# A change to a kernel

A Trainium2 kernel in raw Bass. Each change is traced through the code before it is run; then its result is given, and at the end why.

## The inputs

From the reference program:

~~~python
kernel_name = 'mk_seq_preln_d2_jaxref_r8_07df1a'
~~~

The reference program's inputs, by name, type and shape:

~~~text
L0_attn_x: float32 [4, 1024, 256]
L0_attn_W_Q: float32 [256, 256]
L0_attn_W_K: float32 [256, 256]
L0_attn_W_V: float32 [256, 256]
L0_attn_W_O: float32 [256, 256]
L0_ffn_gate_w: float32 [32, 256]
L0_ffn_gate_bias: float32 [32]
L0_ffn_fc1_w: float32 [128, 256]
L0_ffn_fc2_w: float32 [256, 128]
L0_ffn_w1: float32 [32, 128, 128]
L0_ffn_w2: float32 [32, 128, 128]
L0_ffn_shared_up_w: float32 [512, 256]
L0_ffn_shared_down_w: float32 [256, 512]
L1_attn_slope_rate: float32 [16, 1, 1]
L1_attn_w_qkv: float32 [256, 6144]
L1_attn_w_gate: float32 [256, 2048]
L1_attn_w_out: float32 [2048, 256]
L1_attn_rms_weight: float32 [2048]
L1_ffn_gate_weight: float32 [128, 256]
L1_ffn_gate_up_proj: float32 [48, 192, 256]
L1_ffn_down_proj: float32 [48, 256, 96]
L1_ffn_old_to_new: int32 [128]
~~~

## The kernel

This version passes the check below. Parts that the changes do not touch are left out, as marked.

~~~python
import itertools
from contextlib import ExitStack
import concourse.bass as bass
from concourse import mybir
F32 = mybir.dt.float32
F32R = mybir.dt.float32r
BF16 = mybir.dt.bfloat16
U32 = mybir.dt.uint32
I32 = mybir.dt.int32
ALU = mybir.AluOpType
ACT = mybir.ActivationFunctionType
AX = mybir.AxisListType
P = 128
D = 256
KD = D // P
BATCH, SEQ = 4, 1024
# ... lines 17 to 19 left out
CHUNKS = T // CHUNK
# ... lines 21 to 23 left out
def done(step):
    return step + 1 + CREDIT
class Phase:
# ... lines 27 to 35 left out
    def sb(self, name, shape, dt=F32):
        return self.ctx.enter_context(self.nc.sbuf_tensor(f"{self.name}_{name}", shape, dt))
    def ps(self, name, shape, dt=F32):
        return self.ctx.enter_context(self.nc.psum_tensor(f"{self.name}_{name}", shape, dt))
# ... lines 40 to 73 left out
def attention_inputs_phase(nc, a, x, X, raw, q_parts, k_parts, v_rows, QR, KR, V, ident, identb, mask_q):
    R, G8 = 2 * KD, CHUNKS
    with Phase(nc, "inp") as ph:
        WH = ph.sb("WH", [P, KD, 3, D], F32R)
# ... lines 78 to 84 left out
        XH = ph.sb("XH", [P, 2, KD, CHUNK], F32R)
# ... lines 86 to 109 left out
        def _(sp):
# ... lines 111 to 118 left out
            for g in range(CHUNKS):
                for r, (w, m) in enumerate(HALVES):
# ... lines 121 to 128 left out
                    if 0 <= k < NLOAD:
                        to, source = first_unit[k]
# ... lines 131 to 161 left out
        def _(act):
            act.preload_act_table(ACT.Sqrt)
            def roots(g):
                act.wait_ge(var_ready, g + 1)
                nc.scalar.activation(std[:, cols_of(g)], std[:, cols_of(g)], ACT.Sqrt).then_inc(std_ready, 1)
            def make_rows(g):
                if g >= 2:
                    act.wait_ge(transposed, g - 1)
                act.wait_ge(scale_ready, g + 1)
                for j, t in enumerate(tiles_of(g)):
                    ins = nc.scalar.activation(rows[:, g % 2, j, :], X[:, t, :], ACT.Identity,
                                               bias=shift[:, t:t + 1], scale=rstd[:, t:t + 1])
                ins.then_inc(rows_ready, 1)
# ... lines 175 to 223 left out
        def _(dve):
            def variances(g):
                if g % (XN // TPC) == 0:
                    dve.wait_ge(x_in[g // (XN // TPC)], 16)
                for t in tiles_of(g):
                    nc.vector.bn_stats(stats[:, t, :], X[:, t, :]).then_inc(stats_ready, 1)
                dve.wait_ge(stats_ready, (g + 1) * TPC)
                for t in tiles_of(g):
                    nc.vector.bn_aggr(mv[:, t, :], stats[:, t, :]).then_inc(mv_ready, 1)
                dve.wait_ge(mv_ready, (g + 1) * TPC)
                nc.vector.tensor_scalar(std[:, cols_of(g)], mv[:, cols_of(g), 1], 1.0e-5, None, ALU.add)\
                    .then_inc(var_ready, 1)
            def scales(g):
                dve.wait_ge(std_ready, g + 1)
                nc.vector.reciprocal(rstd[:, cols_of(g)], std[:, cols_of(g)]).then_inc(rstd_ready, 1)
                dve.wait_ge(rstd_ready, g + 1)
                nc.vector.scalar_tensor_tensor(shift[:, cols_of(g)], mv[:, cols_of(g), 0], -1.0, rstd[:, cols_of(g)],
                                               ALU.mult, ALU.mult).then_inc(scale_ready, 1)
# ... lines 242 to 245 left out
            def remainder(g, r):
# ... lines 247 to 250 left out
                nc.vector.tensor_tensor(rest[:, r], PQ[:, r], parts[:, r, 0], ALU.subtract).then_inc(rest_ready, 1)
                if r % 2 == 0:
                    nc.vector.tensor_tensor(parts[:, r, 1], PQ[:, r], parts[:, r, 0], ALU.subtract).then_inc(mid_dve, 1)
# ... lines 254 to 257 left out
            dve.wait_ge(wh_ready, 1)
            nc.vector.tensor_tensor(WL[:], raw[:], WH[:].bitcast(F32), ALU.subtract).then_inc(wl_ready, 1)
# ... lines 260 to 315 left out
def score_phase(nc, q_parts, k_parts, v_rows, max_rows, QR, KR, V, AO, ident, identb, mask_q, slope, decays, kdec,
# ... lines 317 to 356 left out
        kind, part = word[0], [int(x) for x in word[1:].split(".") if x]
# ... lines 358 to 360 left out
    with Phase(nc, "score") as ph:
# ... lines 362 to 392 left out
        def _(sp):
            sp.sem_inc(m_out, 16)
            def load(n):
                for to, source in unit_loads(n, q_parts, k_parts, v_rows, QR, KR, V):
                    sp.dma_start(to, source).then_inc(loaded[n % SLOTS], 16)
# ... lines 398 to 421 left out
        def _(pool):
# ... lines 423 to 439 left out
            def max_parts(n):
# ... lines 441 to 449 left out
                nc.gpsimd.tensor_tensor(mrest[:], mx[:], mparts[:, :, 0, :], ALU.subtract).then_inc(mr1, 1)
                nc.gpsimd.tensor_tensor(mparts[:, :, 1, :], mx[:], mparts[:, :, 0, :], ALU.subtract).then_inc(mm, 1)
# ... lines 452 to 473 left out
        def _(pe):
# ... lines 475 to 513 left out
            def values(n, s):
                half, g = STEPS[s]
                u, st = n % SLOTS, n * NSTEPS + s
                if g == 0:
                    pe.wait_ge(act_o, done(2 * n + half - 1))
                pe.wait_ge(act_p, done(n * NS + (s + 1) * HG - 1))
                if CUTS[s]:
                    pe.wait_ge(pool_cut, done(n * NCUTS + sum(CUTS[:s + 1]) - 1))
                items, _ = layout(half, GROUPS[half][g])
                last = s == LAST_OF[half]
                for j, (kt, q0, nq, at) in enumerate(items):
                    for h in range(HG):
                        ins = nc.tensor.matmul(PV[VW * h:VW * (h + 1), q0:q0 + nq], V[:, u, kt, h, :],
                                               PR[:, st % BUFS, h, at:at + nq], start=(g == 0 and j == 0),
                                               stop=(last and j == len(items) - 1), skip_group_check=True)
                ins.then_inc(pe_pv, 1)
# ... lines 530 to 558 left out
        def _(act):
# ... lines 560 to 569 left out
            def copy_out(n, half):
                act.wait_ge(pe_ot, done(2 * n + half - 1))
                act.wait_ge(pe_pv, done(n * NSTEPS + LAST_OF[half]))
                nc.scalar.activation(OS[:], PV[:], ACT.Copy).then_inc(act_o, 1)
            def max_row(n):
                act.wait_ge(m_tr, done(n))
                act.wait_ge(m_out, (n + 1) * 16)
                nc.scalar.activation(mrow[:], TRB[0:TERMS * HG, :], ACT.Copy).then_inc(m_row, 1)
# ... lines 578 to 634 left out
def attention_layer(nc, a, x, X, held, ident, decays, kdec, bdec):
# ... lines 636 to 639 left out
    with ExitStack() as c:
# ... lines 641 to 645 left out
        with nc.sbuf_tensor("A_w_qkv", [P, KD, 3, D], F32) as raw:
# ... lines 647 to 651 left out
EXPERTS, LAT, INTER, SHARED = 32, 128, 128, 512
# ... lines 653 to 655 left out
NW = LAT + SHARED
def front_phase(nc, a, AO, X, LH, LL, first_w, roots, ident, out, odd, rows):
    E, G, N = EXPERTS, GROUPS_E, PER_GROUP
# ... lines 659 to 662 left out
    with Phase(nc, "front") as ph:
# ... lines 664 to 667 left out
        WH = ph.sb("WH", [P, KD, NW], F32R)
# ... lines 669 to 683 left out
        XH = ph.sb("XH", [P, 2, KD, CHUNK], F32R)
# ... lines 685 to 712 left out
        HP = ph.ps("HP", [P, 3, CHUNK])
# ... lines 714 to 719 left out
        (pe_a, act_ah, dve_al, pe_p, dve_p, stats_ready, mv_ready, var_ready, std_ready, rstd_ready, scale_ready,
         lines_ready, pe_n, act_xh, dve_xl, pe_l, act_lh, dve_ll, pe_h, act_r, act_su, pe_s, dve_s) = ph.sems(
# ... lines 722 to 732 left out
        def _(sp):
# ... lines 734 to 740 left out
            for to, source in first_w:
                sp.dma_start(to, source).then_inc(first_in, 16)
# ... lines 743 to 750 left out
            for c in range(CHUNKS):
                sp.wait_ge(act_ro, c + 1)
                sp.dma_start(roots[c], rootT[:, c % 2]).then_inc(stored[c % 2], 16)
# ... lines 754 to 758 left out
        def _(pool):
            nc.gpsimd.memset(zero[:], 0.0).then_inc(zeroed, 1)
            pool.wait_ge(gh_ready, 1)
            nc.gpsimd.tensor_tensor(GL[:], wg[:], GH[:].bitcast(F32), ALU.subtract).then_inc(gl_ready, 1)
            pool.wait_ge(wh_ready, 1)
            nc.gpsimd.tensor_tensor(WL[:], wu[:], WH[:].bitcast(F32), ALU.subtract).then_inc(wl_ready, 1)
        @block.tensor
        def _(pe):
            def attended(g):
                if g >= 1:
                    pe.wait_ge(dve_al, g)
                if g >= 2:
                    pe.wait_ge(dve_xl, g - 1)
# ... lines 772 to 776 left out
            def normalised(g):
                pe.wait_ge(lines_ready, g + 1)
                pe.wait_ge(dve_al, min(g + 2, CHUNKS))
                if g >= 1:
                    pe.wait_ge(dve_xl, g)
# ... lines 782 to 810 left out
            def gates(g):
                pe.wait_ge(dve_xl, g + 1)
                pe.wait_ge(gl_ready, 1)
                if g >= 1:
                    pe.wait_ge(dve_ll, g)
                product(2, (GH, GL), 0, E, g).then_inc(pe_g, 1)
            def latent(g):
                pe.wait_ge(wl_ready, 1)
                pe.wait_ge(act_sig, g + 1)
                product(2, (WH, WL), 0, P, g).then_inc(pe_l, 1)
            def inner(g, s):
# ... lines 822 to 824 left out
                product(s % 2, (WH, WL), LAT + s * P, P, g).then_inc(pe_h, 1)
# ... lines 826 to 887 left out
        def _(act):
            def attended(g):
# ... lines 890 to 892 left out
                nc.scalar.activation(AH_[:], TR[:], ACT.Copy).then_inc(act_ah, 1)
            def latent_high(g):
                act.wait_ge(pe_l, g + 1)
                nc.scalar.activation(LH[:, g * CHUNK:(g + 1) * CHUNK], HP[:, 2], ACT.Copy).then_inc(act_lh, 1)
# ... lines 897 to 904 left out
            def high(g):
                act.wait_ge(pe_n, g + 1)
                if g >= 2:
                    act.wait_ge(pe_h, (g - 1) * SB)
                nc.scalar.activation(XH[:, g % 2], TR[:], ACT.Copy).then_inc(act_xh, 1)
# ... lines 910 to 914 left out
            def normalise(g):
                act.wait_ge(var_ready, g + 1)
                nc.scalar.activation(std[:], std[:], ACT.Sqrt).then_inc(std_ready, 1)
            def make_lines(g):
                act.wait_ge(scale_ready, g + 1)
# ... lines 920 to 925 left out
            def score_copy(g):
# ... lines 927 to 929 left out
                nc.scalar.activation(scores[:, g // 2 % 2, g % 2 * TPC:(g % 2 + 1) * TPC, :],
                                     RT[:, 0:TPC * E].rearrange("p (t e) -> p t e", e=E), ACT.Copy).then_inc(act_sc, 1)
            def square_roots(b):
                act.wait_ge(positive, b + 1)
                nc.scalar.activation(root[:], root[:], ACT.Sqrt).then_inc(rooted, 1)
            def root_copy(c):
# ... lines 936 to 938 left out
                nc.scalar.activation(rootT[:, c % 2], RT[0:E, :], ACT.Copy).then_inc(act_ro, 1)
            act.wait_ge(wo_in, 16)
            nc.scalar.activation(WOH[:], wo[:], ACT.Copy).then_inc(woh_ready, 1)
            for i in range(STEPS):
# ... lines 943 to 948 left out
                if i == 0:
                    act.wait_ge(wg_in, 16)
                    nc.scalar.activation(GH[:], wg[:], ACT.Copy).then_inc(gh_ready, 1)
                    act.wait_ge(wu_in, 32)
                    nc.scalar.activation(WH[:], wu[:], ACT.Copy).then_inc(wh_ready, 1)
# ... lines 954 to 978 left out
        def _(dve):
# ... lines 980 to 985 left out
            def attended_low(g):
                dve.wait_ge(act_ah, g + 1)
                tt(AL_[:], TR[:], AH_[:].bitcast(F32), ALU.subtract).then_inc(dve_al, 1)
            def latent_low(g):
                cols = slice(g * CHUNK, (g + 1) * CHUNK)
                dve.wait_ge(act_lh, g + 1)
                tt(LL[:, cols], HP[:, 2], LH[:, cols].bitcast(F32), ALU.subtract).then_inc(dve_ll, 1)
            def low(g):
                dve.wait_ge(act_xh, g + 1)
                tt(XL[:, g % 2], TR[:], XH[:, g % 2].bitcast(F32), ALU.subtract).then_inc(dve_xl, 1)
# ... lines 996 to 1000 left out
            def variances(g):
                if g >= 1:
                    dve.wait_ge(lines_ready, g)
                for t in range(TPC):
                    dve.wait_ge(dve_p, tile(g, t) + 1)
                    nc.vector.bn_stats(stats[:, t, :], X[:, tile(g, t), :]).then_inc(stats_ready, 1)
                for t in range(TPC):
                    dve.wait_ge(stats_ready, tile(g, t) + 1)
                    nc.vector.bn_aggr(mv[:, t, :], stats[:, t, :]).then_inc(mv_ready, 1)
                dve.wait_ge(mv_ready, tile(g, TPC))
                ts(std[:], mv[:, :, 1], 1.0e-5, None, ALU.add).then_inc(var_ready, 1)
            def scales(g):
                dve.wait_ge(std_ready, g + 1)
                nc.vector.reciprocal(rstd[:], std[:]).then_inc(rstd_ready, 1)
                dve.wait_ge(rstd_ready, g + 1)
                nc.vector.scalar_tensor_tensor(shift[:], mv[:, :, 0], -1.0, rstd[:], ALU.mult, ALU.mult)\
                    .then_inc(scale_ready, 1)
# ... lines 1018 to 1075 left out
            tt(WOL[:], wo[:], WOH[:].bitcast(F32), ALU.subtract).then_inc(wol_ready, 1)
# ... lines 1077 to 1123 left out
WG = 8
def experts_phase(nc, X, LH, LL, roots, views, wraw, fc2, W1H, W1L, W2H, W2L):
    E = EXPERTS
    AHEAD = 4
# ... lines 1128 to 1131 left out
    with Phase(nc, "experts") as ph:
# ... lines 1133 to 1138 left out
        HP = ph.ps("HP", [P, BUFS, CHUNK])
# ... lines 1140 to 1183 left out
        def _(dve):
            nc.vector.memset(Y[:], 0.0).then_inc(y_set, 1)
            for w in range(2):
                dve.wait_ge(act_w, w + 1)
                nc.vector.tensor_tensor(LOW[w][:, 0:WG, :], wraw[:, 0, w], HIGH[w][:, 0:WG, :].bitcast(F32),
                                        ALU.subtract).then_inc(dve_wl, 1)
# ... lines 1190 to 1199 left out
            def low(g, e):
                n = g * E + e
                dve.wait_ge(pe_y, done(n - BUFS))
                dve.wait_ge(act_hh, done(n))
                nc.vector.tensor_tensor(hl[:, e % BUFS], h[:, e % BUFS], hh[:, e % BUFS].bitcast(F32), ALU.subtract)\
                    .then_inc(dve_hl, 1)
# ... lines 1206 to 1220 left out
        def _(pool):
            give_credit(pool, pool_hl)
            def low(g, e):
                n = g * E + e
                pool.wait_ge(pe_y, done(n - BUFS))
                pool.wait_ge(act_hh, done(n))
                nc.gpsimd.tensor_tensor(hl[:, e % BUFS], h[:, e % BUFS], hh[:, e % BUFS].bitcast(F32), ALU.subtract)\
                    .then_inc(pool_hl, 1)
# ... lines 1229 to 1231 left out
            def weight_high(w, e):
                raw, landed, count = part(w, e)
                pool.wait_ge(landed, count)
                nc.gpsimd.tensor_scalar(HIGH[w][:, e:e + HALF, :], raw, 1.0, None, ALU.mult).then_inc(pool_wh, 1)
            def weight_low(w, e):
                raw, landed, count = part(w, e)
# ... lines 1238 to 1242 left out
                nc.gpsimd.tensor_tensor(LOW[w][:, e:e + HALF, :], raw, HIGH[w][:, e:e + HALF, :].bitcast(F32),
                                        ALU.subtract).then_inc(pool_wl, 1)
# ... lines 1245 to 1266 left out
            low(0, 23)
            weight_low(1, 28)
            low(0, 27)
            low(0, 31)
            with pool.Fori(1, CHUNKS) as g:
                for e in range(3, E, 4):
                    low(g, e)
        @block.scalar
        def _(act):
# ... lines 1276 to 1282 left out
            def copy_y(g, v):
                act.wait_ge(pe_o, done(2 * g - 1))
                act.wait_ge(pe_y, done(g * E - 1))
                nc.scalar.activation(y[:], Y[:, v], ACT.Copy).then_inc(act_y, 1)
            for q in range(2):
                for w in range(2):
                    if q == 1:
                        act.wait_ge(raw_in[q * 2 + w], 16)
                    nc.scalar.activation(HIGH[w][:, q * WG:(q + 1) * WG, :], wraw[:, q, w], ACT.Copy).then_inc(act_w, 1)
# ... lines 1292 to 1301 left out
        def _(pe):
# ... lines 1303 to 1336 left out
            for e in range(AHEAD):
                up(0, e, 0)
            pe.wait_ge(dve_wl, 2)
            with pe.Fori(0, CHUNKS // 2) as i:
                for v in range(2):
                    g = i * 2 + v
                    for e in range(E):
                        to = g + (e + AHEAD) // E
                        up(to, (e + AHEAD) % E, to % CHUNKS if v and e + AHEAD >= E else to)
# ... lines 1346 to 1351 left out
def latent_moe_layer(nc, a, X, AO, held, ident, out, odd, rows):
    with ExitStack() as c:
        LH = c.enter_context(nc.sbuf_tensor("B_LH", [P, T], F32R))
        LL = c.enter_context(nc.sbuf_tensor("B_LL", [P, T], F32R))
        wraw = c.enter_context(nc.sbuf_tensor("B_wraw", [P, 2, 2, WG, P], F32))
        fc2 = c.enter_context(nc.sbuf_tensor("B_fc2", [P, D], F32))
        roots = nc.dram_tensor("B_roots", (CHUNKS, EXPERTS, CHUNK), F32, kind="Internal").ap()
        views = (a["L0_ffn_w1"].rearrange("e l i -> l e i"), a["L0_ffn_w2"].rearrange("e i l -> i e l"))
        first = [(wraw[:, 0, w], views[w][:, 0:WG, :]) for w in range(2)]
        first += [(fc2[:], a["L0_ffn_fc2_w"])]
        front_phase(nc, a, AO, X, LH, LL, first, roots, ident, out, odd, rows)
# ... lines 1363 to 1365 left out
        experts_phase(nc, X, LH, LL, roots, views, wraw, fc2, W1H, W1L, W2H, W2L)
def linear_attention_phase(nc, X, XH, XL, ident, raw, wo_raw, dec_in, w_qkv, w_gate, w_out, rms_w, decays, kdec, bdec,
                           acc, rs, x_rows, x_first, later):
    H, DH, BLK = LH, 128, LBLK
    NBLK = SEQ // BLK
    HD = H * DH
    B4 = BATCH
    with Phase(nc, "lin") as ph:
        WH = ph.sb("WH", [P, 4, KD, 2 * DH], F32R)
# ... lines 1375 to 1381 left out
        o2sum = ph.sb("o2sum", [P, NBLK, B4, BLK])
# ... lines 1383 to 1403 left out
        S = ph.ps("S", [P, B4, P])
        KT = ph.ps("KT", [P, B4, P])
        O = ph.ps("O", [P, B4, P])
        OUT = ph.ps("OUT", [P, 2, 2, D])
        VP = ph.ps("VP", [P, 2, 2 * DH])
        (w_in, wo_in, wo_scaled, woh_ready, act_goh, dve_gol, rms_in, dec_loaded, x_in, dec_ready, wh_ready, wl_ready, wo_ready, memsets, sum_set,
         pe_q, pe_k, pe_v, pe_g, pe_s, pe_o, pe_kv, pe_out0, pe_out1, pe_sum,
         act_q, act_k, act_v, act_g, act_sq, pool_qd, pool_sum,
         dve_sd, dve_kd, dve_kv, dve_go, dve_acc0, dve_acc1, mean_ready, root_ready) = ph.sems(
            "w_in wo_in wo_scaled woh_ready act_goh dve_gol rms_in dec_loaded x_in dec_ready wh_ready wl_ready wo_ready memsets sum_set "
            "pe_q pe_k pe_v pe_g pe_s pe_o pe_kv pe_out0 pe_out1 pe_sum "
            "act_q act_k act_v act_g act_sq pool_qd pool_sum "
            "dve_sd dve_kd dve_kv dve_go dve_acc0 dve_acc1 mean_ready root_ready")
        pe_out = (pe_out0, pe_out1)
        dve_acc = (dve_acc0, dve_acc1)
        (stats_ready, mv_ready, var_ready, std_ready, rstd_ready, scale_ready, rows_ready, pe_t, act_xh, dve_xl, later_in,
         saved_first, saved_rest) = ph.sems("stats_ready mv_ready var_ready std_ready rstd_ready scale_ready rows_ready "
                                            "pe_t act_xh dve_xl later_in saved_first saved_rest")
        dve_kblk = ph.sem("dve_kblk")
        k_out = [ph.sem(f"k_out{j}") for j in range(2)]
        k_in = [ph.sem(f"k_in{j}") for j in range(2)]
        xh = XH[:].rearrange("p k (b c l) -> p k b c l", b=B4, c=NBLK)
# ... lines 1426 to 1434 stand in the diff
        PARTS = (slice(0, 2), slice(2, 4))
        HP, TURNS = H // 2, 2 * NBLK
        LAST = NBLK - 1
        STATES = 2 * LAST
        QUADS = P // 32
# ... lines 1440 to 1447 stand in the diff
            def load_pair(g):
                for w in range(3):
                    sp.dma_start(raw[:, w], wqkv_v[:, :, bass.ds(g * 2 * DH + w * HD, 2 * DH)]).then_inc(w_in, 16)
                sp.dma_start(raw[:, G], wg_v[:, :, bass.ds(g * 2 * DH, 2 * DH)]).then_inc(w_in, 16)
# ... lines 1452 to 1458 left out
            for c in range(NBLK):
                sp.dma_start(to_rows[c], x_v[:, :, c, :]).then_inc(saved_first if c < EARLY else saved_rest, 16)
            for to, source in later:
                sp.dma_start(to, source).then_inc(later_in, 16)
# ... lines 1463 to 1465 left out
            def key_rows(g, c, j):
                n, m = g * STATES + 2 * c + j, g * LAST + c
# ... lines 1468 to 1475 left out
            def head_pair(g, following):
                for c, j in itertools.product(range(NBLK), range(2)):
                    c1, j1 = after(c, j)
                    if (c, j) == (LAST, 1):
                        key_rows(g + 1, 0, 0)
                    elif c1 < LAST:
                        key_rows(g, c1, j1)
                    elif (c1, j1) == (LAST, 0):
# ... lines 1484 to 1489 left out
            sp.wait_ge(saved_first, 16 * EARLY)
            sp.wait_ge(saved_rest, 16 * (NBLK - EARLY))
            sp.wait_ge(pe_t, KD * NBLK)
# ... lines 1493 to 1497 left out
            sp.wait_ge(w_in, 64 * (HP + 1))
# ... lines 1499 to 1501 left out
            sp.wait_ge(k_out[0], 16 * (HP * LAST + 2))
            sp.wait_ge(k_in[0], 16 * QUADS * (HP * LAST + 2))
            sp.wait_ge(k_out[1], 16 * (HP * LAST + 1))
            sp.wait_ge(k_in[1], 16 * QUADS * (HP * LAST + 1))
        @block.gpsimd
        def _(pool):
# ... lines 1508 to 1510 left out
            with pool.Fori(0, HP) as g:
                for c, j in itertools.product(range(NBLK), range(2)):
                    i = g * TURNS + 2 * c + j
# ... lines 1514 to 1523 left out
        def _(act):
            act.preload_act_table(ACT.Sqrt)
            give_credit(act, act_q, act_k, act_v, act_g, act_sq, act_goh)
            def roots(run):
                cols = slice(RUNS_OF[run][0] * B4, RUNS_OF[run][1] * B4)
# ... lines 1529 to 1535 stand in the diff
                    t = c * B4 + b
# ... lines 1537 to 1545 stand in the diff
                act.wait_ge(pe_v, done(load * TURNS - 1))
                for pair in PARTS:
                    nc.scalar.activation(WH[:, pair], raw[:, pair], ACT.Copy).then_inc(wh_ready, 1)
            def queries(n, u):
# ... lines 1550 to 1552 left out
                nc.scalar.activation(qT[:, u], PJ[:, 0], ACT.Silu).then_inc(act_q, 1)
            def keys(n, u):
                act.wait_ge(pe_k, done(n))
                nc.scalar.activation(kT[:, u], PJ[:, 1], ACT.Silu).then_inc(act_k, 1)
            def qk(n, u):
                queries(n, u)
                keys(n, u)
            def values(m, slot, half):
                act.wait_ge(pe_v, done(m))
                nc.scalar.activation(v[:, slot, 2 * half:2 * half + 2, :], VP[:], ACT.Silu).then_inc(act_v, 1)
            def gates(n, u):
                act.wait_ge(dve_go, done(n - 2))
                act.wait_ge(pe_g, done(n))
                nc.scalar.activation(gT[:, u], PJ[:, 0], ACT.Tanh, scale=0.5).then_inc(act_g, 1)
            def square(i):
                act.wait_ge(dve_go, done(i))
                act.wait_ge(pool_sum, done(i - 1))
                nc.scalar.activation(o2[:], O[:], ACT.Square).then_inc(act_sq, 1)
            def gated_high(i):
                act.wait_ge(pe_out1, done(i - 1))
                act.wait_ge(dve_go, done(i))
# ... lines 1574 to 1604 stand in the diff
                        keys(i + 1, 1)
                        square(i)
                        gates(i + 1, 1)
                    elif c < LAST:
                        qk(i + 1, 1 - j)
                        gated_high(i)
                        square(i)
                        values(g * TURNS + 2 * (c + 1) + j, (c + 1) % 2, j)
                        gates(i + 1, 1 - j)
                    else:
                        weights_high(g + 1)
                        gated_high(i)
                        square(i)
                        qk(i + 1, 0)
                        values(i + 1, 0, 0)
                        gates(i + 1, 0)
                        values(i + 2, 0, 1)
# ... lines 1622 to 1625 left out
            nc.scalar.activation(rs[:], rs[:], ACT.Sqrt).then_inc(root_ready, 1)
        @block.tensor
        def _(pe):
            give_credit(pe, pe_q, pe_k, pe_v, pe_g, pe_s, pe_o, pe_kv, pe_out0, pe_out1)
            def project(bank, w, c, j, sem):
                n = 0
                for a, x in ((WH, xh), (WH, xl), (WL, xh)):
# ... lines 1633 to 1648 left out
            def project_g(n, c, j):
                pe.wait_ge(act_q, done(n))
                project(0, G, c, j, pe_g)
            def project_v(m, c, half, load):
                if c == 0:
                    pe.wait_ge(wl_ready, 2 * load + 2)
                pe.wait_ge(act_v, done(m - 1))
                for b in range(2):
                    n = 0
                    for x, a in ((xh, WH), (xl, WH), (xh, WL)):
                        for k in range(KD):
                            ins = nc.tensor.matmul(VP[:, b, :], x[:, k, 2 * half + b, c, :], a[:, V, k, :],
                                                   start=(n == 0), stop=(n == 3 * KD - 1))
                            n += 1
                ins.then_inc(pe_v, 1)
            def output(i, g, j):
                pe.wait_ge(dve_gol, done(i))
                pe.wait_ge(wo_ready, 2 * g + j + 1)
                for half in range(2):
                    pe.wait_ge(dve_acc[half], done(i - 1))
                    for b in range(2):
                        for n, (x, w) in enumerate(((goh, WOH), (goh, WOL), (gol, WOH))):
# ... lines 1671 to 1687 stand in the diff
            project_g(0, 0, 0)
            project_v(1, 0, 1, 0)
# ... lines 1690 to 1698 stand in the diff
                        ins = nc.tensor.matmul(S[:, b, :], kT[:, j, b, :], qT[:, j, b, :], start=True, stop=True)
# ... lines 1700 to 1713 stand in the diff
                    pe.wait_ge(act_sq, done(i - 1))
                    for b in range(B4):
                        ins = nc.tensor.matmul(O[:, b, :], v[:, c % 2, b, j * DH:(j + 1) * DH], sd[:, b, :],
                                               start=True, stop=(c == 0))
                        if c:
                            ins = nc.tensor.matmul(O[:, b, :], kv[:, j, b, :], qd[:, b, :], start=False, stop=True)
                    ins.then_inc(pe_o, 1)
                    if c < LAST:
                        if (c, j) != (0, 0):
                            pe.wait_ge(dve_kv, g * STATES + 2 * c + j)
                        pe.wait_ge(dve_kd, done(g * STATES + 2 * c + j))
                        for b in range(B4):
# ... lines 1726 to 1741 stand in the diff
                    else:
                        project_qk(i + 1, 0, 0, g + 1)
                        project_v(i + 1, 0, 0, g + 1)
                        output(i, g, j)
                        project_g(i + 1, 0, 0)
                        project_v(i + 2, 0, 1, g + 1)
# ... lines 1748 to 1751 left out
            pe.wait_ge(pool_sum, done(H * NBLK - 1))
            pe.wait_ge(act_v, done(H * NBLK + 1))
            VS = VP[:].rearrange("p b l -> p (b l)")
            for b in range(B4):
                for c in range(NBLK):
                    t = b * NBLK + c
                    ins = nc.tensor.matmul(VS[:, t:t + 1], o2sum[:, c, b, :], ones[:, 0:1], start=True, stop=True)
            ins.then_inc(pe_sum, 1)
# ... lines 1760 to 1766 stand in the diff
                pair = PARTS[part]
                nc.vector.tensor_tensor(WL[:, pair], raw[:, pair], WH[:, pair].bitcast(F32), ALU.subtract)\
                    .then_inc(wl_ready, 1)
            def weights_out(load, heads):
                dve.wait_ge(wo_in, (load + 1) * 16)
                for j in range(2):
# ... lines 1773 to 1778 left out
                    nc.vector.tensor_tensor(WOL[:, j], WO[:, j], WOH[:, j].bitcast(F32), ALU.subtract)\
                        .then_inc(wo_ready, 1)
            def add_output(i, c, new=False):
                if new:
                    dve.wait_ge(saved_first, 16 * EARLY)
                    if c >= EARLY:
                        dve.wait_ge(saved_rest, 16 * (NBLK - EARLY))
                for half in range(2):
                    dve.wait_ge(pe_out[half], done(i))
                    dve.wait_ge(dve_acc[half], done(i - 1))
                    dst = acc_v[:, 2 * half:2 * half + 2, c, :]
                    if new:
# ... lines 1791 to 1801 stand in the diff
                cols = slice(blocks[0] * B4, (blocks[-1] + 1) * B4)
                dve.wait_ge(mv_ready, cols.stop)
                nc.vector.tensor_scalar(std[:, cols], mv[:, cols, 1], 1.0e-5, None, ALU.add).then_inc(var_ready, 1)
            def scales(run):
                cols = slice(RUNS_OF[run][0] * B4, RUNS_OF[run][1] * B4)
                dve.wait_ge(std_ready, run + 1)
                nc.vector.reciprocal(rstd[:, cols], std[:, cols]).then_inc(rstd_ready, 1)
# ... lines 1809 to 1838 stand in the diff
                        dve.wait_ge(dec_loaded, (g + 1) * 16)
                        nc.vector.tensor_scalar(dec[:], dec_in[:], 1.0, None, ALU.mult).then_inc(dec_ready, 1)
                        dve.wait_ge(dec_ready, g + 1)
                    dve.wait_ge(pe_s, done(i))
# ... lines 1843 to 1848 stand in the diff
                            dve.wait_ge(pe_kv, done(g * STATES + 2 * c + j - 1))
                        nc.vector.tensor_scalar(kd[:], krow[:, j], kdec[:, bass.ds(h, 1)], None, ALU.mult)\
                            .then_inc(dve_kd, 1)
                    c1, j1 = after(c, j)
# ... lines 1853 to 1859 stand in the diff
                    dve.wait_ge(pe_o, done(i))
                    dve.wait_ge(act_g, done(i))
                    dve.wait_ge(dve_gol, done(i - 1))
                    nc.vector.scalar_tensor_tensor(go[:], gT[:, j], 1.0, O[:], ALU.add, ALU.mult)\
                        .then_inc(dve_go, 1)
                    if c < LAST:
                        dve.wait_ge(pe_kv, done(g * STATES + 2 * c + j))
                        if c == 0:
                            nc.vector.tensor_copy(kv[:, j], KT[:]).then_inc(dve_kv, 1)
                        else:
                            dve.wait_ge(dve_kv, g * STATES + 2 * (c - 1) + j + 1)
                            nc.vector.scalar_tensor_tensor(kv[:, j], kv[:, j], bdec[:, bass.ds(h, 1)], KT[:],
# ... lines 1872 to 1879 stand in the diff
                    if (c, j) == (LAST, 1):
# ... lines 1881 to 1886 stand in the diff
            with dve.Fori(1, HP) as g:
                head_pair(g, False)
            dve.wait_ge(pe_sum, 1)
            nc.vector.tensor_scalar(rs[:], VP[:].rearrange("p b l -> p (b l)")[:, 0:TILES], 1.0 / HD, 1.0e-6,
# ... lines 1891 to 1893 left out
def linear_attention_layer(nc, a, X, ident, decays, kdec, bdec, acc, rs, gate, o2n, x_rows, x_first):
    with ExitStack() as c:
        XH = c.enter_context(nc.sbuf_tensor("C_XH", [P, KD, T], F32R))
        XL = c.enter_context(nc.sbuf_tensor("C_XL", [P, KD, T], F32R))
        raw = c.enter_context(nc.sbuf_tensor("C_w", [P, 4, KD, 2 * P], F32))
# ... lines 1899 to 1903 left out
        linear_attention_phase(nc, X, XH, XL, ident, raw, wo_raw, dec_in, w_qkv, w_gate, w_out,
                               a["L1_attn_rms_weight"], decays, kdec, bdec, acc, rs, x_rows, x_first, later)
KEPT, OLD, WIDTH, CAP, TOP_D = 48, 128, 96, 96, 8
# ... lines 1907 to 1910 left out
def ranking_phase(nc, raw, o2n, x_rows, x_first, acc, rs, ident, rows, out, idx):
# ... lines 1912 to 1916 left out
    with Phase(nc, "rank") as ph:
# ... lines 1918 to 1924 left out
        XH = ph.sb("XH", [P, 2, KD, CHUNK], F32R)
# ... lines 1926 to 1956 left out
        before = ph.sb("before", [P, 2, KEPT], BF16)
# ... lines 1958 to 1975 left out
        (stats_ready, mv_ready, var_ready, std_ready, rstd_ready, scale_ready, lines_ready, transposed, high_ready,
         low_ready, stored0, stored1) = ph.sems(
            "stats_ready mv_ready var_ready std_ready rstd_ready scale_ready lines_ready transposed high_ready "
# ... lines 1979 to 1991 left out
        def run_of(g):
            return [r for r, (first, _) in enumerate(VARY) if first == g]
# ... lines 1994 to 2023 left out
        def _(pool):
# ... lines 2025 to 2041 left out
            def rounds(g):
                if g is not None:
# ... lines 2044 to 2046 left out
                    nc.gpsimd.tensor_scalar(t2[:], u[:, g % 2], 0.5625, ROUND, ALU.subtract, ALU.add)\
# ... lines 2048 to 2051 left out
                    nc.gpsimd.tensor_scalar(hi[:, g % 2], t2[:], ROUND, None, ALU.subtract).then_inc(pool_hi, 1)
# ... lines 2053 to 2055 left out
                    nc.gpsimd.tensor_tensor(lo[:, g % 2], u[:, g % 2], hi[:, g % 2], ALU.subtract).then_inc(pool_lo, 1)
# ... lines 2057 to 2162 left out
        def _(act):
            act.wait_ge(pe_gt, 1)
            nc.scalar.activation(GT[:].rearrange("p k n -> p (k n)"), tr[:, 0, 0:KD * P], ACT.Copy).then_inc(act_gt, 1)
            def roots(run):
                part = slice(VARY[run][0] * TPC, VARY[run][1] * TPC)
                act.wait_ge(var_ready, run + 1)
                nc.scalar.activation(std[:, part], std[:, part], ACT.Sqrt).then_inc(std_ready, 1)
            def make_lines(g):
                for run in run_of(g):
                    act.wait_ge(scale_ready, run + 1)
# ... lines 2173 to 2183 left out
            nc.scalar.activation(GH[:].rearrange("p k n -> p (k n)"), tr[:, 1, 0:KD * KEPT], ACT.Copy).then_inc(act_gh, 1)
            for i in range(STEPS):
# ... lines 2186 to 2188 left out
                if g is not None:
# ... lines 2190 to 2192 left out
                    nc.scalar.activation(XH[:, g % 2], tr[:], ACT.Copy).then_inc(high_ready, 1)
# ... lines 2194 to 2227 left out
        def _(dve):
# ... lines 2229 to 2248 left out
            def scales(run):
                part = slice(VARY[run][0] * TPC, VARY[run][1] * TPC)
                dve.wait_ge(std_ready, run + 1)
                nc.vector.reciprocal(rstd[:, part], std[:, part]).then_inc(rstd_ready, 1)
                dve.wait_ge(rstd_ready, run + 1)
                nc.vector.scalar_tensor_tensor(shift[:, part], mv[:, part, 0], -1.0, rstd[:, part],
                                               ALU.mult, ALU.mult).then_inc(scale_ready, 1)
# ... lines 2256 to 2281 left out
            tt(GL[:].rearrange("p k n -> p (k n)"), tr[:, 1, 0:KD * KEPT],
               GH[:].rearrange("p k n -> p (k n)").bitcast(F32), ALU.subtract).then_inc(gates_ready, 1)
# ... lines 2284 to 2286 left out
            for i in range(STEPS):
# ... lines 2288 to 2290 left out
                if g is not None:
                    dve.wait_ge(high_ready, g + 1)
                    tt(XL[:, g % 2], tr[:], XH[:, g % 2].bitcast(F32), ALU.subtract).then_inc(low_ready, 1)
# ... lines 2294 to 2366 left out
def kept_experts_phase(nc, a, rows, out, odd, idx, ident):
    gu = a["L1_ffn_gate_up_proj"]
    dn = a["L1_ffn_down_proj"]
    S = SLOTS
    with Phase(nc, "kept") as ph:
# ... lines 2372 to 2381 left out
        w_in = [ph.sem(f"w_in{u}") for u in range(S)]
# ... lines 2383 to 2386 left out
        sums = (out, odd)
        block = ph.block()
        @block.sync
        def _(sp):
            def load(e, u):
                sp.dma_start(GU[:, u], gu[bass.ds(e, 1)].rearrange("e (k p) n -> p (e k) n", p=P)).then_inc(w_in[u], 16)
                sp.dma_start(DN[:, u], dn[bass.ds(e, 1)].rearrange("e i n -> i (e n)")).then_inc(w_in[u], 16)
# ... lines 2394 to 2430 left out
        def _(pe):
# ... lines 2432 to 2457 left out
            def weighed(i, u):
                pe.wait_ge(w_in[u], (i + 1) * 32)
# ... lines 2460 to 2475 left out
        def _(act):
            act.preload_act_table(ACT.Silu)
            give_credit(act, act_x, act_g)
            with act.Fori(0, KEPT // S) as i:
                for u in range(S):
# ... lines 2481 to 2487 left out
                    nc.scalar.activation(sg[:, b], GP[:, b, 0:CAP], ACT.Silu).then_inc(act_g, 1)
# ... lines 2489 to 2505 left out
def build_program(nc, a, out):
    x = a["L0_attn_x"].rearrange("b s d -> (b s) d")
    with ExitStack() as ctx:
        def keep(name, shape, dt=F32):
            return ctx.enter_context(nc.sbuf_tensor(name, shape, dt))
# ... lines 2511 to 2517 left out
        odd = nc.dram_tensor("odd_sums", (T + SPARE, D), F32, kind="Internal").ap()
# ... lines 2519 to 2521 left out
        raw = keep("D_w_gate", [P, KD, OLD])
# ... lines 2523 to 2552 left out
~~~

## The check

Each version is built for the chip and then run in the instruction-level simulator with its race detector on. The run must end, and the outputs must be finite and agree with the reference within bounds. A version can fail by a data race, a semaphore race, a deadlock, NaN or inf, wrong values, a read of memory that it has not written, or a refusal by the build. The simulator fills memory that was never written with NaN and refuses most reads of bytes that still belong to an earlier tile.

## Change 1, to the kernel above

~~~diff
--- before.py
+++ after.py
@@ -1426,9 +1426,10 @@
         xl = XL[:].rearrange("p k (b c l) -> p k b c l", b=B4, c=NBLK)
         acc_v = acc[:].rearrange("p (b c) n -> p b c n", b=B4)
         x_v = X[:].rearrange("p (b c) n -> p b c n", b=B4)
-        EARLY = 2
+        EARLY = 3
+        AHEAD = 3
         rows = x_first.rearrange("p (u b) n -> p u b n", b=B4)
-        RUNS_OF = ((0, EARLY), (EARLY, NBLK))
+        RUNS_OF = ((0, 1), (1, EARLY), (EARLY, NBLK))
         wqkv_v = w_qkv.rearrange("(k p) n -> p k n", p=P)
         wg_v = w_gate.rearrange("(k p) n -> p k n", p=P)
         Q, K, V, G = range(4)
@@ -1440,8 +1441,12 @@
         block = ph.block()
         def after(c, j):
             return (c, 1) if j == 0 else ((c + 1) % NBLK, 0)
-        def turned_rows(c, k):
-            return (KT if c == 0 and k == 1 else S)[:]
+        def turned_rows(n):
+            return (S, KT, O)[n][:] if n < AHEAD else S[:]
+        def turn_of(unit):
+            return unit + AHEAD if unit + AHEAD < KD * NBLK else None
+        def run_of(c):
+            return [r for r, (a, b) in enumerate(RUNS_OF) if a <= c < b][0]
         @block.sync
         def _(sp):
             sp.dma_start(rms[:], rms_w.rearrange("(h p) -> p h", p=P), allow_slow_non_contiguous=True).then_inc(rms_in, 16)
@@ -1529,7 +1534,7 @@
                 act.wait_ge(var_ready, run + 1)
                 nc.scalar.activation(std[:, cols], std[:, cols], ACT.Sqrt).then_inc(std_ready, 1)
             def make_rows(c):
-                act.wait_ge(scale_ready, 1 if c < EARLY else 2)
+                act.wait_ge(scale_ready, run_of(c) + 1)
                 if c >= 2:
                     act.wait_ge(pe_t, KD * (c - 1))
                 for b in range(B4):
@@ -1537,9 +1542,9 @@
                     ins = nc.scalar.activation(rows[:, c % 2, b], x_v[:, b, c, :], ACT.Identity, bias=shift[:, t:t + 1],
                                                scale=rstd[:, t:t + 1])
                 ins.then_inc(rows_ready, 1)
-            def high(c, k):
-                act.wait_ge(pe_t, KD * c + k + 1)
-                nc.scalar.activation(xh[:, k, :, c, :], turned_rows(c, k), ACT.Copy).then_inc(act_xh, 1)
+            def high(n):
+                act.wait_ge(pe_t, n + 1)
+                nc.scalar.activation(xh[:, n % KD, :, n // KD, :], turned_rows(n), ACT.Copy).then_inc(act_xh, 1)
             def weights_high(load):
                 act.wait_ge(w_in, (load + 1) * 64)
                 act.wait_ge(pe_g, done(load * TURNS - 1))
@@ -1574,31 +1579,34 @@
                 nc.scalar.activation(goh[:], go[:], ACT.Copy).then_inc(act_goh, 1)
             roots(0)
             make_rows(0)
-            weights_high(0)
+            roots(1)
+            make_rows(1)
             act.preload_act_table(ACT.Silu)
-            for k in range(KD):
-                high(0, k)
-            make_rows(1)
+            for n in range(KD):
+                high(n)
             qk(0, 0)
+            high(KD)
             values(0, 0, 0)
             gates(0, 0)
             values(1, 0, 1)
-            act.preload_act_table(ACT.Sqrt)
-            roots(1)
-            act.preload_act_table(ACT.Silu)
+            make_rows(2)
             def head_pair(g, first):
                 for c, j in itertools.product(range(NBLK), range(2)):
                     i = g * TURNS + 2 * c + j
-                    if first and j == 0 and c < LAST:
-                        qk(i + 1, 1)
-                        high(c + 1, 0)
+                    if first and turn_of(2 * c + j) is not None:
+                        n = turn_of(2 * c + j)
+                        qk(i + 1, 1 - j)
+                        high(n)
                         gated_high(i)
                         square(i)
-                        high(c + 1, 1)
-                        gates(i + 1, 1)
-                        if c + 2 < NBLK:
-                            make_rows(c + 2)
-                        values(g * TURNS + 2 * (c + 1), (c + 1) % 2, 0)
+                        values(g * TURNS + 2 * (c + 1) + j, (c + 1) % 2, j)
+                        gates(i + 1, 1 - j)
+                        if (c, j) == (0, 1):
+                            act.preload_act_table(ACT.Sqrt)
+                            roots(2)
+                            act.preload_act_table(ACT.Silu)
+                        if j == 0 and (n + 1) // KD + 1 < NBLK:
+                            make_rows((n + 1) // KD + 1)
                     elif (c, j) == (LAST, 0):
                         queries(i + 1, 1)
                         gated_high(i)
@@ -1671,17 +1679,17 @@
                             ins = nc.tensor.matmul(OUT[:, half, b, :], x[:, 2 * half + b, :], w[:, j],
                                                    start=(n == 0), stop=(n == 2))
                     ins.then_inc(pe_out[half], 1)
-            def turn_rows(c, k):
+            def turn_rows(n, unit=None):
+                c, k = n // KD, n % KD
                 pe.wait_ge(rows_ready, c + 1)
-                if c:
-                    pe.wait_ge(dve_sd, done(2 * (c - 1)))
-                    pe.wait_ge(dve_xl, KD * c + k)
-                to = turned_rows(c, k)
+                if unit is not None:
+                    pe.wait_ge(dve_sd, done(unit))
+                to = turned_rows(n)
                 for b in range(B4):
                     ins = nc.tensor.transpose(to[:, b, :], rows[:, c % 2, b, k * P:(k + 1) * P], ident[:])
                 ins.then_inc(pe_t, 1)
-            for k in range(KD):
-                turn_rows(0, k)
+            for n in range(AHEAD):
+                turn_rows(n)
             pe.wait_ge(dve_xl, KD)
             project_qk(0, 0, 0, 0)
             project_v(0, 0, 0, 0)
@@ -1690,9 +1698,9 @@
             def head_pair(g, first):
                 for c, j in itertools.product(range(NBLK), range(2)):
                     i = g * TURNS + 2 * c + j
-                    turning = first and j == 0 and c < LAST
-                    if first and j == 1 and c < LAST:
-                        pe.wait_ge(dve_xl, KD * (c + 2))
+                    n = turn_of(2 * c + j) if first else None
+                    if first and i and turn_of(i - 1) is not None:
+                        pe.wait_ge(dve_xl, turn_of(i - 1) + 1)
                     pe.wait_ge(act_k, done(i))
                     pe.wait_ge(dve_sd, done(i - 1))
                     for b in range(B4):
@@ -1700,14 +1708,16 @@
                     ins.then_inc(pe_s, 1)
                     if c < LAST:
                         project_qk(i + 1, c + j, 1 - j, g)
-                        if turning:
-                            turn_rows(c + 1, 0)
+                        if n is not None:
+                            turn_rows(n, i)
                     elif j == 0:
                         project_q(i + 1, c, 1, g)
                         pe.wait_ge(dve_kv, g * STATES + 2 * c - 1)
                     else:
                         output(i - 1, g, 0)
                         pe.wait_ge(dve_kv, g * STATES + 2 * c)
+                    if first and i == 0:
+                        pe.wait_ge(dve_xl, AHEAD)
                     pe.wait_ge(act_v, done(g * TURNS + 2 * c + 1))
                     pe.wait_ge(dve_sd, done(i))
                     pe.wait_ge(pool_qd, done(i))
@@ -1726,16 +1736,11 @@
                             ins = nc.tensor.matmul(KT[:, b, :], kd[:, b, :], v[:, c % 2, b, j * DH:(j + 1) * DH],
                                                    start=True, stop=True)
                         ins.then_inc(pe_kv, 1)
-                        if turning:
-                            turn_rows(c + 1, 1)
-                            project_g(i + 1, c, 1)
-                            output(i, g, 0)
+                        if first and j == 0:
                             pe.wait_ge(dve_xl, KD * (c + 2))
-                            project_v(g * TURNS + 2 * (c + 1), c + 1, 0, g)
-                        else:
-                            project_v(g * TURNS + 2 * (c + 1) + j, c + 1, j, g)
-                            project_g(i + 1, c + j, 1 - j)
-                            output(i, g, j)
+                        project_v(g * TURNS + 2 * (c + 1) + j, c + 1, j, g)
+                        project_g(i + 1, c + j, 1 - j)
+                        output(i, g, j)
                     elif j == 0:
                         project_k(i + 1, c, 1)
                         project_g(i + 1, c, 1)
@@ -1760,7 +1765,6 @@
         @block.vector
         def _(dve):
             nc.vector.memset(ones[:], 1.0).then_inc(memsets, 1)
-            dve.wait_ge(rms_in, 16)
             give_credit(dve, dve_sd, dve_kd, dve_go, dve_gol, dve_acc0, dve_acc1)
             def weights_low(load, part):
                 dve.wait_ge(wh_ready, 2 * load + part + 1)
@@ -1791,11 +1795,12 @@
                         nc.vector.tensor_copy(dst, OUT[:, half]).then_inc(dve_acc[half], 1)
                     else:
                         nc.vector.tensor_tensor(dst, OUT[:, half], dst, ALU.add).then_inc(dve_acc[half], 1)
-            def variances(run):
-                blocks = range(*RUNS_OF[run])
+            def sums(blocks):
                 for c in blocks:
                     for b in range(B4):
                         nc.vector.bn_stats(stats[:, c * B4 + b, :], x_v[:, b, c, :]).then_inc(stats_ready, 1)
+            def variances(run):
+                blocks = range(*RUNS_OF[run])
                 dve.wait_ge(stats_ready, B4 * (blocks[-1] + 1))
                 for t in range(blocks[0] * B4, (blocks[-1] + 1) * B4):
                     nc.vector.bn_aggr(mv[:, t, :], stats[:, t, :]).then_inc(mv_ready, 1)
@@ -1809,30 +1814,40 @@
                 dve.wait_ge(rstd_ready, run + 1)
                 nc.vector.scalar_tensor_tensor(shift[:, cols], mv[:, cols, 0], -1.0, rstd[:, cols], ALU.mult, ALU.mult)\
                     .then_inc(scale_ready, 1)
-            def low(c, k):
-                dve.wait_ge(act_xh, KD * c + k + 1)
-                nc.vector.tensor_tensor(xl[:, k, :, c, :], turned_rows(c, k), xh[:, k, :, c, :].bitcast(F32), ALU.subtract)\
+            def low(n):
+                dve.wait_ge(act_xh, n + 1)
+                c, k = n // KD, n % KD
+                nc.vector.tensor_tensor(xl[:, k, :, c, :], turned_rows(n), xh[:, k, :, c, :].bitcast(F32), ALU.subtract)\
                     .then_inc(dve_xl, 1)
+            def first_weights(part):
+                nc.vector.tensor_copy(WH[:, PARTS[part]], raw[:, PARTS[part]]).then_inc(wh_ready, 1)
             def key_blocks(i, g, c, j):
                 dve.wait_ge(k_out[j], 16 * (g * LAST + c + 1))
                 dve.wait_ge(act_k, done(i))
                 nc.vector.transpose(kblk[:, j].rearrange("p b l -> p (b l)"), kT[:, j].rearrange("p b l -> p (b l)"))\
                     .then_inc(dve_kblk, 1)
+            sums(range(1))
             variances(0)
             scales(0)
+            sums(range(1, EARLY))
+            variances(1)
+            scales(1)
+            dve.wait_ge(w_in, 64)
+            for part in range(2):
+                first_weights(part)
             weights_low(0, 0)
-            for k in range(KD):
-                low(0, k)
+            for n in range(KD):
+                low(n)
             weights_low(0, 1)
+            key_blocks(0, 0, 0, 0)
+            low(KD)
+            dve.wait_ge(rms_in, 16)
             weights_out(0, (slice(0, 1), slice(1, 2)))
-            variances(1)
-            key_blocks(0, 0, 0, 0)
-            scales(1)
             dve.wait_ge(memsets, 1)
             def head_pair(g, first):
                 for c, j in itertools.product(range(NBLK), range(2)):
                     i, h = g * TURNS + 2 * c + j, g * 2 + j
-                    turning = first and j == 0 and c < LAST
+                    turning = first and turn_of(2 * c + j) is not None
                     if (c, j) == (0, 0):
                         dve.wait_ge(pool_qd, done(i - 1))
                         dve.wait_ge(dve_sd, done(i - 1))
@@ -1843,6 +1858,8 @@
                     dve.wait_ge(pe_o, done(i - 1))
                     nc.vector.tensor_tensor(sd[:], S[:], dec[:, j, 1:2, :].to_broadcast([P, B4, BLK]),
                                             ALU.mult).then_inc(dve_sd, 1)
+                    if first and (c, j) == (1, 0):
+                        scales(2)
                     if c < LAST:
                         dve.wait_ge(k_in[j], 16 * QUADS * (g * LAST + c + 2))
                         if (c, j) != (0, 0):
@@ -1853,7 +1870,9 @@
                     if c1 < LAST and (c, j) != (LAST, 1):
                         key_blocks(i + 1, g, c1, j1)
                     if turning:
-                        low(c + 1, 0)
+                        low(turn_of(2 * c + j))
+                    if first and c == 0:
+                        sums((6,) if j else (3,))
                     if (c, j) == (LAST, 1):
                         weights_low(g + 1, 0)
                         weights_low(g + 1, 1)
@@ -1872,8 +1891,6 @@
                                                            ALU.mult, ALU.add).then_inc(dve_kv, 1)
                     if (c, j) == (LAST, 1):
                         add_output(i - 1, c, new=first)
-                    if turning:
-                        low(c + 1, 1)
                     dve.wait_ge(act_goh, done(i))
                     dve.wait_ge(pe_out1, done(i - 1))
                     nc.vector.tensor_tensor(gol[:], go[:], goh[:].bitcast(F32), ALU.subtract).then_inc(dve_gol, 1)
@@ -1881,6 +1898,10 @@
                         key_blocks(i + 1, g + 1, 0, 0)
                     if (c, j) != (LAST, 0):
                         add_output(i, c, new=first and j == 0)
+                    if first and c == 0:
+                        sums((7,) if j else (4, 5))
+                        if j:
+                            variances(2)
                     if (c, j) == (LAST, 1):
                         weights_out(g + 1, [bass.ds((h + 1 + k) % H, 1) for k in range(2)])
             head_pair(0, True)
~~~

### Trace

1. Hunks in order.
- Constants: `EARLY` 2 to 3, new `AHEAD = 3`, `RUNS_OF` now three runs. Touches the statistics columns and the saved_first/saved_rest split.
- `turned_rows(n)` picks S, KT, O for n = 0, 1, 2 and S afterwards; new `turn_of` and `run_of`.
- ScalarE: `make_rows` waits for `scale_ready >= run_of(c) + 1`; `high(n)` is indexed by a flat n.
- ScalarE prologue: `weights_high(0)` is gone, `roots(1)` moves forward, `make_rows(2)` ends it. The first head pair has `high(n)` in every turning unit, `roots(2)` at (0, 1), and `make_rows` at even units.
- TensorE: `turn_rows(n, unit)`, three turns in the prologue, new dve_xl waits, and a merged tail.
- VectorE: `rms_in` wait moved, `sums` split from `variances`, `low(n)`, `first_weights` writing WH, `scales(2)` at (1, 0), and `sums`/`variances(2)` spread over c = 0.

2. Constants. `sums((7,) ...)` and `x_v` as `p (b c) n` fit NBLK = 8: SEQ is 1024 and the block is 128 wide (`stats` columns c*4+b, 32 in all). So LAST = 7, TURNS = 16, KD = 2. `RUNS_OF = ((0, 1), (1, 3), (3, 8))`. `run_of(0)=0`, `run_of(1)=run_of(2)=1`, `run_of(3..7)=2`. `turn_of(unit)` is 3 at unit 0, 4 at unit 1, 15 at unit 12, and None from unit 13.

3. WH now comes from VectorE. Does anything read it early? `dve.wait_ge(w_in, 64)` covers the four loads of 16. `first_weights` gives wh_ready 1 and 2; `weights_low(0, part)` waits for part + 1, so the read after write on VectorE has its semaphore. The Trainium skill, on VectorE, says that the pipeline drain does not make such a read safe, so that wait is needed, and it is present. The printed `project_v` waits for `wl_ready, 2 * load + 2`, which follows WH. ScalarE's increments for load 1 come after its `pe_v` wait, and pe_v of load 0 needs wl_ready 2, so wh_ready's two incrementing engines are ordered. The copy is SBUF to SBUF, F32 into F32R, with equal shapes. This closes.

4. Prologue statistics. VectorE: `sums(range(1))` gives stats_ready 4; `variances(0)` waits for 4; `scales(0)` waits for std_ready 1. ScalarE: `roots(0)` gives std_ready 1; `make_rows(0)` waits for scale_ready 1. VectorE then goes through blocks 1 and 2, `variances(1)` waits for 12, ScalarE `roots(1)` gives std_ready 2, `scales(1)` gives scale_ready 2, and `make_rows(1)` passes its wait for 2. rows_ready is then 2, so `turn_rows(0..2)` pass.

5. Prologue banks. n = 0 goes to S, 1 to KT, 2 to O. `high(0), high(1)`, then `low(0), low(1)` give dve_xl 2, which TensorE awaits with `pe.wait_ge(dve_xl, KD)`. Can the first scores overwrite S too early? Their position is after that wait, so low(0) is done. O and KT are first rewritten after `pe.wait_ge(dve_xl, AHEAD)` at i = 0, and low(2) is the third increment, so its reads are over. ScalarE's `high(KD)` sits after `qk(0, 0)`, and VectorE's `low(KD)` after `key_blocks(0, 0, 0, 0)`, whose printed wait is for act_k; both are served by the first q/k projection. `make_rows(2)` waits for pe_t >= 2 and scale_ready >= 2; both hold.

6. Turn in unit 0. `turn_rows(3, 0)`: rows_ready >= 2 holds, `dve_sd` done(0) covers the read of S, and S is rewritten. Unit 1's scores wait for `dve_xl >= turn_of(0) + 1 = 4`, that is low(3). The unit 0 `project_v` of block 1 waits for `dve_xl >= 4` as well. Middle, unit 6: n = 9 is block 4, k 1; unit 7's scores wait for dve_xl 10. Last, unit 12: n = 15, and unit 13 waits for 16. The bank sequence closes.

7. ScalarE unit 0, in program order: `qk(1, 1)`, `high(3)`, `gated_high(0)`, `square(0)`, `values(2, 1, 0)`, `gates(1, 1)`, then
`if j == 0 and (n + 1) // KD + 1 < NBLK: make_rows((n + 1) // KD + 1)`.
With n = 3 the argument is 4 // 2 + 1 = 3, so this is `make_rows(3)`. Its slot is 3 % 2 = 1; the pe_t wait is KD * 2 = 4, met by turns 0..3, so the slot is free. Its first wait is `act.wait_ge(scale_ready, run_of(3) + 1)`, which is 3. Who raises scale_ready to 3?

8. Each `scales(run)` gives one increment, and `scale_ready` is not in the printed `give_credit` lists of ScalarE, TensorE or VectorE. The calls are `scales(0)` and `scales(1)` in the prologue and `scales(2)` at `if first and (c, j) == (1, 0)`. At unit 0 the count is at most 2. Could VectorE run ahead to unit 2? `scales(2)` begins with `dve.wait_ge(std_ready, 3)`. std_ready reaches 3 only by `roots(2)`, which ScalarE issues under `if (c, j) == (0, 1)`, after unit 0 in its own stream. The Trainium skill's PSUM page states that the ScalarE queue is strict FIFO, and an `act.wait_ge` placed earlier holds what follows. The cycle is therefore: `make_rows(3)` waits for scale_ready 3, that needs `scales(2)`, that needs std_ready 3, and that needs `roots(2)` behind `make_rows(3)`.

9. Does the earlier form show that wait value to be harmless? There `make_rows(2)` in unit (0, 0) waited for scale_ready 2, but `roots(1)` stood before the head pair, and `scales(1)` before VectorE's loop. Here the last run's root moved inside the loop, one unit after the first user. The var_ready side does not help either: `variances(2)` closes VectorE's unit (0, 1), also later.

10. The rest, briefly. stats_ready for run 2: block 3, then 4 and 5, then 6, then 7 gives 32 before the wait for 32. Later `make_rows(c + 3)` at unit (c, 0) needs pe_t 2c + 4, which the same unit's turn supplies. `saved_first` with EARLY = 3 counts 48 and `saved_rest` 80, and the printed waits use the same names. `rms_in` is still awaited before `weights_out`. Nothing there fails earlier. `project_q`/`project_qk` bodies are left out and the verdict does not need them.

11. Weighing. Banks, rows slots and WH handoff close on the printed waits. The one fault is certain on every schedule: in the first unit of the linear attention phase, ScalarE stops in `make_rows(3)` on a semaphore value that only its own later `roots(2)` can bring about. TensorE and VectorE should drain a little further and then stop on ScalarE's semaphores. The forecast is a deadlock.

Verdict before the run: it deadlocks (chance of passing: 3 in 100).

### Result

The version deadlocked.

~~~text
DeadlockException: Deadlock detected!
simulate(): machine quiescent with 23 timeline(s) still parked — deadlock:
  core 0 I-14744: parked on SemWait { wait: SyncWait { sync_type: semaphore, id: 153, ant_name: Some("lin_dve_kblk"), wait_mode: sem_ge_imm, wait_value: Some(3), wait_reg: None }, receive_overhead_ns: 0 }
  core 0 I-15202: parked on SemWait { wait: SyncWait { sync_type: semaphore, id: 129, ant_name: Some("lin_act_sq"), wait_mode: sem_ge_reg, wait_value: None, wait_reg: Some("Pool_tmp_15195") }, receive_overhead_ns: 8 }
  core 0 I-15387: parked on SemWait { wait: SyncWait { sync_type: semaphore, id: 145, ant_name: Some("lin_scale_ready"), wait_mode: sem_ge_imm, wait_value: Some(3), wait_reg: None }, receive_overhead_ns: 4 }
  core 0 I-16249: parked on SemWait { wait: SyncWait { sync_type: semaphore, id: 125, ant_name: Some("lin_act_q"), wait_mode: sem_ge_imm, wait_value: Some(7), wait_reg: None }, receive_overhead_ns: 29 }
  core 0 I-18811: parked on SemWait { wait: SyncWait { sync_type: semaphore, id: 126, ant_name: Some("lin_act_k"), wait_mode: sem_ge_imm, wait_value: Some(7), wait_reg: None }, receive_overhead_ns: 7 }
[cut]
~~~

## Trying a fix

Steps 7 and 8 found it: the parked `lin_scale_ready` wait for 3 is `make_rows(3)` in unit 0, ahead of `roots(2)`. A repair must put that user after `roots(2)`; odd units still produce every block before its turn.

~~~diff
--- before.py
+++ after.py
@@ -1606,5 +1606,5 @@
                             roots(2)
                             act.preload_act_table(ACT.Silu)
-                        if j == 0 and (n + 1) // KD + 1 < NBLK:
+                        if j == 1 and (n + 1) // KD + 1 < NBLK:
                             make_rows((n + 1) // KD + 1)
                     elif (c, j) == (LAST, 0):
~~~

At units 1, 3, 5, 7 and 9 the formula gives blocks 3 to 7, whose first turns come at units 3, 5, 7, 9 and 11. The `pe_t` waits hold. In unit 1 `make_rows(3)` waits for `scales(2)`, which needs only unit 2's scores, already fed by `qk(2, 0)` and `high(4)`. The remaining risk is a later race or deadlock, likely in left-out lines, that this stop hid; the printed waits show none, so a pass is favoured. Chance of passing: 82 in 100.

The patched version passed the check.

The pass bears out the cycle. The patch cures it, with no check loosened, but gives up one unit of lead for each of `make_rows(3)` to `make_rows(7)`; the patched version was not run on a chip. "must" is too strong: block 3 could join run 1, with its statistics moved ahead, so that `make_rows(3)` waits for `scale_ready` 2 instead. "needs only unit 2's scores" is false: `scales(2)` also waits for `std_ready`, and the product before it for `dve.wait_ge(pe_o, done(i - 1))`.

## Why change 1 failed

The rule comes from the code: a wait may not precede, in its own stream, the instruction its value depends on. Before the change the last run's root stood ahead of the head pair, and every user of that run stood in the head pair, after it. A chip would hang too, by the same program order (not run); the Trainium skill's page on hangs lists unsatisfiable semaphore waits as a cause.

The trace in hindsight. The forecast was right, by the true cause; steps 7 and 8 decided it. One remark in step 5 is incomplete: `key_blocks` prints two waits, for `k_out[j]` and for `act_k`, and the q/k projection serves only the second; the verdict does not rest on it. Recounted: turn 15 at unit 12, and 48 and 80 for the saved semaphores hold. The result settles that VectorE could not supply the third increment. The patched version's pass bears out, for the simulator, the bank, WH and statistics handoffs that the repair leaves alone. Steps 2 and 5 used left-out lines only for NBLK, the block width and the projection bodies.

To carry over. When a wait, or a step that feeds it, is moved in a pipeline, follow the awaited value back through the other engines and check that each step of the waiting engine's own stream on which it depends is issued before the wait. Where statistics are split into runs, do so for the run of each block.
